# A change to a kernel

A Trainium2 kernel in Tile. Each change is traced through the code before it is run; then its result is given, and at the end why.

## The inputs

The reference program's inputs, by name, type and shape:

~~~text
x: float32 [1, 512, 512]
ctx_1024: float32 [1, 8192, 512]
itok_BxS_0_4095: int32 [1, 512]
itok_BxS2_1_4095: int32 [1, 8192]
L0_xattn_W_q: float32 [512, 512]
L0_xattn_b_q: float32 [512]
L0_xattn_W_kv: float32 [512, 1024]
L0_xattn_b_kv: float32 [1024]
L0_xattn_W_o: float32 [512, 512]
L0_xattn_b_o: float32 [512]
L0_attn_w_qkv: float32 [512, 1536]
L0_attn_w_o: float32 [512, 512]
L0_attn_log_scale: float32 [16]
L0_ffn_router_w: float32 [32, 512]
L0_ffn_router_bias: float32 [32]
L0_ffn_gate_w: float32 [32, 128, 512]
L0_ffn_up_w: float32 [32, 128, 512]
L0_ffn_down_w: float32 [32, 512, 128]
L0_ffn_sgate_w: float32 [512, 512]
L0_ffn_sup_w: float32 [512, 512]
L0_ffn_sdown_w: float32 [512, 512]
~~~

## The kernel

This version passes the check below. Parts that the changes do not touch are left out, as marked.

~~~python
import numpy as np
import concourse.bass as bass
import concourse.bacc as _bacc
import concourse.tile as tile
from concourse import mybir
from concourse.bass_utils import run_bass_kernel_spmd
F32 = mybir.dt.float32
F32R = mybir.dt.float32r
F16 = mybir.dt.float16
I32 = mybir.dt.int32
U32 = mybir.dt.uint32
AF = mybir.ActivationFunctionType
ALU = mybir.AluOpType
AX = mybir.AxisListType
PSUM = bass.MemoryType.PSUM
ENGINES = {mybir.EngineType.PE}
DRAM = bass.MemoryType.DRAM
# ... lines 18 to 21 left out
BT = 256
NB = T2 // BT
E = 32
SCALE = float(1.0 / np.sqrt(32.0))
MROW = 64.0
TWO_PI_1 = 6.28125
TWO_PI_2 = float(np.floor((2 * np.pi - TWO_PI_1) * 2.0**20) / 2.0**20)
TWO_PI_3 = float(np.float32(2 * np.pi - TWO_PI_1 - TWO_PI_2))
INV_2PI = float(np.float32(1 / (2 * np.pi)))
MAGIC = 12582912.0
PI_LO = 3.1415925
HALF_PI = float(np.float32(np.pi / 2))
LN2_HI = 0.693359375
LN2_LO = float(np.float32(np.log(2.0) - 0.693359375))
ZEROS_IM = (14.134725142, 21.022039639, 25.01085758, 30.424876126, 32.935061588, 37.586178159,
            40.918719012, 43.327073281, 48.005150881, 49.773832478, 52.970321478, 56.446247697,
            59.347044003, 60.831778525, 65.112544048, 67.079810529)
C_ID = 0
C_EJ = 128
# ... lines 41 to 47 stand in the diff
    c[:, C_ID:C_ID + 128] = np.eye(128)
    m = np.arange(32)
    for j in range(4):
        c[:, C_EJ + 32 * j:C_EJ + 32 * j + 32] = (m % 4 == j)[None, :]
        c[:, C_SEL + 128 * j:C_SEL + 128 * j + 128] = p[:, None] == (32 * (p // 32) + j)[None, :]
    rope = np.float32(1) / (10000.0 ** (np.arange(0, 32, 2) / 32)).astype(np.float32)
    gamma = np.asarray(ZEROS_IM, np.float32)
    c[:, C_FREQ] = rope[p % 16]
# ... lines 56 to 62 stand in the diff
    r = np.zeros((4, 8192), np.float16)
    r[2:4] = MROW
    return r
# ... lines 66 to 71 stand in the diff
    def __init__(self, pool, bufs):
        self.pool, self.bufs = pool, bufs
    def tile(self, shape, dtype, **kw):
        kw.setdefault("bufs", self.bufs)
        return self.pool.tile(shape, dtype, **kw)
class Kernel:
    def __init__(self, tc, nc, t, nb=NB, dbg=None):
        self.tc, self.nc, self.t, self.nb, self.dbg = tc, nc, t, nb, dbg or {}
        self.limit = 1.0e30
    def pool(self, name, bufs=1, side="left", space=None):
        kw = {} if space is None else {"space": space}
        return self.tc.tile_pool(name=name, bufs=bufs, side=side, reuse_waits="tile", **kw)
    def split(self, hi, lo, src, lo_eng=None, hi_eng=None):
        nc = self.nc
        if hi_eng is None:
            nc.scalar.copy(hi, src)
        else:
            hi_eng.tensor_copy(hi, src)
        (lo_eng or nc.vector).tensor_tensor(lo, src, hi if hi.dtype == F16 else hi.bitcast(F32), ALU.subtract)
    def mm3(self, out, terms, start=True, stop=True):
        n = len(terms)
        for i, (lh, ll, rh, rl) in enumerate(terms):
            self.nc.tensor.matmul(out, lh, rh, start=start and i == 0, stop=False)
            self.nc.tensor.matmul(out, lh, rl, start=False, stop=False)
            self.nc.tensor.matmul(out, ll, rh, start=False, stop=stop and i == n - 1)
    def sincos(self, cos, sin, ang, pool, tag, n, eng):
        nc = self.nc
        k = pool.tile([128, n], F32, tag=tag, name="sc_k")
        hp = self.cst[:, C_FREQ + 2:C_FREQ + 3]
        eng.tensor_scalar(k[:], ang, INV_2PI, MAGIC, ALU.mult, ALU.add)
        eng.tensor_scalar(k[:], k[:], MAGIC, None, ALU.subtract)
        for c in (TWO_PI_1, TWO_PI_2, TWO_PI_3):
            eng.scalar_tensor_tensor(ang, k[:], -c, ang, ALU.mult, ALU.add)
# ... lines 105 to 109 left out
    def ln_stats(self, xs, pool):
        nc = self.nc
        n = len(xs)
        mv = pool.tile([128, n, 2], F32, tag="ln_mv", name="ln_mv", bufs=2)
        for i, x in enumerate(xs):
            st = pool.tile([128, 6], F32, tag="ln_st", name="ln_st", bufs=2)
            nc.vector.bn_stats(st[:], x)
            nc.vector.bn_aggr(mv[:, i, :], st[:])
        v = pool.tile([128, 3, n], F32, tag="ln_v", name="ln_v", bufs=2)
        v, y, w = v[:, 0, :], v[:, 1, :], v[:, 2, :]
        nc.vector.tensor_scalar(v, mv[:, :, 1], 1e-5, None, ALU.add)
        nc.vector.tensor_scalar(y.bitcast(I32), v.bitcast(I32), 1, None, ALU.logical_shift_right)
        nc.vector.tensor_scalar(y.bitcast(I32), y.bitcast(I32), -1.0, float(0x5F3759DF), ALU.mult, ALU.add)
        for _ in range(4):
            nc.vector.tensor_tensor(w, y, y, ALU.mult)
            nc.vector.scalar_tensor_tensor(w, w, -0.5, v, ALU.mult, ALU.mult)
            nc.vector.scalar_tensor_tensor(y, w, 1.5, y, ALU.add, ALU.mult)
        return [(mv[:, i, 0:1], y[:, i:i + 1]) for i in range(n)]
    def lnT_chunk(self, c, xh, xl, x, pool, psum, tag, stats=None):
        nc = self.nc
        xn = pool.tile([128, 512], F32, tag="xn", name="xn", bufs=2)
        mean, rstd = stats or self.ln_stats([x], pool)[0]
        nc.vector.tensor_scalar(xn[:], x, mean, rstd, ALU.subtract, ALU.mult)
        ps = psum.tile([128, 4, 128], F32, tag=tag, name="lnT")
        for kc in range(4):
# ... lines 135 to 146 left out
        ps = pool.tile([128, 512], F32, tag="proj", name="kps")
# ... lines 148 to 150 left out
    def krot(self, kab, cs, out, n=BT):
        for _ in self.krot_steps(kab, cs, out, n):
            pass
    def krot_steps(self, kab, cs, out, n=BT):
# ... lines 155 to 157 left out
        t1 = self.kpool.tile([128, 2, 2, n], F32, tag="t1", name="t1")
        t2 = self.kpool.tile([128, 2, 2, n], F32, tag="t2", name="t2")
# ... lines 160 to 166 left out
        hl = self.kpool.tile([128, 2, 2, 2, n], F16, tag="hl", name="hl", bufs=2)
# ... lines 168 to 170 left out
        for g in range(2):
            nc.sync.dma_start(out[:, g], hl[:, g].rearrange("p a b n -> p (a b) n"))
    def stack(self, src, dst, order, heads=slice(0, 16)):
        v = src.rearrange("(h i) x t -> x i h t", i=16)
        for r, x in enumerate(order):
# ... lines 176 to 180 left out
    def load_cs(self, b, eng=None):
        cs = self.cpool.tile([128, 2, BT], F32, tag="cs", name="cs", bufs=3)
        for g in range(8):
            (eng or self.nc.gpsimd).dma_start(cs[16 * g:16 * g + 16, :, :], self.cs16[:, :, b * BT:(b + 1) * BT])
        return cs
    def vpiece(self, c, cc, half, st):
        hi, lo = c
        if half == 0:
            st[cc] = st["pool"].tile([128, 512], F32, tag="proj", name="vps")
        ps, t = st[cc], slice(cc * 128, cc * 128 + 128)
        self.mm3(ps[:], [(hi[:, kc, t], lo[:, kc, t], self.wv[0][:, kc, :], self.wv[1][:, kc, :])
                         for kc in ((0, 1), (2, 3))[half]], start=half == 0, stop=half == 1)
        if half == 1:
            v = self.vpool.tile([128, 512], F32, tag="v", name="v", bufs=8)
            self.nc.scalar.copy(v[:], ps[:])
            st.setdefault("v", []).append(v)
    def build(self):
        tc, nc, t = self.tc, self.nc, self.t
        with (self.pool("top") as top, tc.tile_pool(name="dram", bufs=1, space=DRAM) as dpool):
            self.dpool = dpool
            cst = top.tile([128, C_END], F32, name="cst")
            nc.scalar.dma_start(cst[:], t["cst"])
            self.cst = cst
            self.ident = cst[:, C_ID:C_ID + 128]
# ... lines 205 to 211 stand in the diff
            self.xattn()
# ... lines 213 to 223 stand in the diff
                nc.vector.tensor_copy(flag[:], gs[0:1, :])
            ok = nc.values_load(flag[0:1, 0:1], min_val=0, max_val=1,
                                skip_runtime_bounds_check_because="the flag is the result of a comparison")
            with tc.If(ok == 0):
                self.xattn_general()
                self.attn(True)
                self.ffn()
    def load_split(self, pool, staging, name, tag, lo_eng=None, n=512, pieces=1, hi_eng=None):
# ... lines 232 to 236 left out
        for i in range(pieces):
            s = slice(i * step, (i + 1) * step)
            raw = staging[0].tile([128, step, n], F32, tag=staging[1], name=name + "_raw", bufs=staging[2])
# ... lines 240 to 242 left out
    def xattn(self):
# ... lines 244 to 246 left out
        att = left.__enter__()
        right = [self.pool("proj", side="right")]
        self.wp = self.cpool = self.kpool = wp = right[0].__enter__()
        self.vpool = att
        qst = att.tile([128, 16, 512], F16, name="qst")
        ksts = [att.tile([128, 16, BT], F16, name=f"kst{i}") for i in range(3)]
        self.cpool = _Bufs(wp, 2)
        with self.pool("pro") as pro, self.pool("prop", 4, space=PSUM) as prop:
            pos = pro.tile([128, 1280], I32, tag="s4", name="pos")
            nc.gpsimd.dma_start(pos[:, 0:768], t["ypos"][0:1, 0:768].to_broadcast([128, 768]))
            nc.gpsimd.dma_start(pos[:, 768:1280], t["xpos"].to_broadcast([128, 512]))
# ... lines 258 to 270 left out
            xh = pro.tile([128, 4, 512], F32R, tag="s6", name="xh")
            xl = pro.tile([128, 4, 512], F32R, tag="s7", name="xl")
# ... lines 273 to 276 left out
            csa = pro.tile([128, 2, 1280], F32, tag="s2", name="csa")
# ... lines 278 to 326 left out
        with self.pool("loop") as lp:
# ... lines 328 to 332 left out
            spp = spc.__enter__()
# ... lines 334 to 354 left out
            for b in range(nb):
# ... lines 356 to 372 left out
                for u in range(8):
                    cc, j = divmod(u, 4)
# ... lines 375 to 428 left out
    def norm_split(self, pvo, psl, pool, psum, tag, bv, k):
        nc = self.nc
        oh = pool.tile([128, 4, 512], F32R, tag="oh", name="oh")
# ... lines 432 to 457 left out
        for kc in range(4):
# ... lines 459 to 463 left out
    def tables(self, pool):
        nc, t = self.nc, self.t
        pos = pool.tile([128, 1024], I32, tag="s3", name="cpos")
# ... lines 467 to 470 left out
        cs = pool.tile([128, 2, 1024], F32, tag="s6", name="ccs")
# ... lines 472 to 476 left out
        apos = pool.tile([128, 512], F32, tag="xn", name="apos", bufs=2)
        nc.gpsimd.dma_start(apos[:], t["cst2"])
# ... lines 479 to 481 left out
        for g in range(2):
            nc.vector.tensor_scalar(ang[:, g, :], apos[:], self.cst[:, C_FREQ + 1:C_FREQ + 2], es[:, g:g + 1],
                                    ALU.mult, ALU.mult)
        cs = pool.tile([128, 2, 1024], F32, tag="s7", name="acs_sb")
        self.sincos(cs[:, 0, :], cs[:, 1, :], ang[:].rearrange("p g t -> p (g t)"), pool, "s3", 1024, nc.vector)
        nc.gpsimd.dma_start(self.acs[:].rearrange("p (c g) t -> p c (g t)", c=2), cs[:])
    def oproj_chunk(self, c, OT, w, res, out, psum, tag):
        oh, ol = OT
        ps = psum.tile([128, 512], F32, tag=tag, name="o")
        q = slice(c * 128, c * 128 + 128)
        self.mm3(ps[:], [(oh[:, j, q], ol[:, j, q], w[0][:, j, :], w[1][:, j, :]) for j in range(4)])
        self.nc.vector.tensor_tensor(out, ps[:], res, ALU.add)
    def oln(self, OT, w, res, xh, xl, pool, psum):
        for c in range(4):
            self.oproj_chunk(c, OT, w, res[:, c, :], res[:, c, :], psum, "o")
            self.lnT_chunk(c, xh, xl, res[:, c, :], pool, psum, "tr")
    def attn(self, gen):
        tc, nc, t = self.tc, self.nc, self.t
        xpc = self.pool("xp")
        xp = xpc.__enter__()
        self.xpc = xpc
        atc = self.pool("at")
        at = atc.__enter__()
        x = xp.tile([128, 4, 512], F32, name="xres")
        bo = xp.tile([128, 512], F32, name="bo")
        nc.sync.dma_start(x[:], t["x"])
        nc.sync.dma_start(bo[:], t["bo"].to_broadcast([128, 512]))
# ... lines 509 to 515 stand in the diff
        mask, id16 = mk[:, 0:128], mk[:, 128:256]
        qst = at.tile([128, 16, 512], F16, name="qst2")
# ... lines 518 to 529 stand in the diff
            for g in range(2):
                ps = {}
                for w in range(2):
                    ps[w] = psp.tile([128, 2, 512], F32, tag="qk", name="qk")
                for half in range(2):
                    tk = slice(half * 256, half * 256 + 256)
                    for w in range(2):
                        for ab in range(2):
                            o = w * 512 + (g * 2 + ab) * 128
                            self.mm3(ps[w][:, ab, tk], [(wh[:, kc, o:o + 128], wl[:, kc, o:o + 128],
                                                         xh[:, kc, tk], xl[:, kc, tk]) for kc in range(4)])
# ... lines 541 to 558 stand in the diff
                for h in range(16):
                    for qc in range(4):
                        n = 128 * (qc + 1)
                        q = slice(qc * 128, qc * 128 + 128)
                        ps = gmp.tile([128, 512], F32, tag="proj", name="m2ps")
                        nc.tensor.matmul(ps[:, :n], qst[0:96, h, q], kst[0:96, h, :n], start=True, stop=True)
                        nc.vector.tensor_reduce(m[:, qc, h:h + 1], ps[:, :n], AX.X, ALU.max)
                self.put_rows(m, qst, gm, gmp)
        at2c = self.pool("at2")
# ... lines 568 to 574 stand in the diff
                q0 = c * 128
                P = at2.tile([128, 4, 512], F32, tag="P2", name="P2", bufs=2)
                for jj in range(4):
                    h = 4 * j + jj
                    if c == 0 and not gen:
                        ps = spp.tile([128, 512], F32, tag="s", name="ref2")
                        nc.tensor.matmul(ps[96:97, :], kst[0:96, h, 0:1], qst[0:96, h, :], start=True, stop=True,
                                         tile_position=(0, 96))
                        if jj % 2:
                            nc.vector.tensor_scalar(qst[96:97, h, :], ps[96:97, :], -1.0 / MROW, None, ALU.mult)
                        else:
                            nc.scalar.activation(qst[96:97, h, :], ps[96:97, :], AF.Copy, scale=-1.0 / MROW)
                    ps = spp.tile([128, 512], F32, tag="s", name="s2")
                    nc.tensor.matmul(ps[:, q0:], kst[0:98, h, q0:q0 + 128], qst[0:98, h, q0:], start=True, stop=False)
# ... lines 589 to 600 stand in the diff
                    nc.tensor.matmul(pv[32 * jj:32 * jj + 32, q0:], vs[:, c, 128 * j + 32 * jj:128 * j + 32 * jj + 32],
                                     P[:, jj, q0:], start=c == 0, stop=c == 3)
                a = acc[:, 4 * j:4 * j + 4, q0:]
                if c == 0:
                    nc.vector.tensor_copy(a, P[:, :, q0:])
                else:
                    nc.vector.tensor_tensor(a, a, P[:, :, q0:], ALU.add)
                if c == 3:
                    nc.scalar.copy(pvo[:, j, :], pv[:])
            def l_unit(j):
                for c in range(4):
                    nc.tensor.matmul(psl[32 * c:32 * c + 32, :], self.cst[:, C_EJ + 32 * j:C_EJ + 32 * j + 32],
                                     acc[:, 4 * j + c, :], start=j == 0, stop=j == 3)
            prev, pv = None, {}
            for j in range(4):
# ... lines 616 to 626 stand in the diff
                        l_unit(j - 1)
                    prev = (j, c, P, pv[j])
            pv_unit(*prev)
            l_unit(3)
            self.OT = self.norm_split(pvo, psl, self.ow, spp, "s", None, None if gen else 1)
        at2c.__exit__(None, None, None)
        atc.__exit__(None, None, None)
    def open_o(self, name):
        self.owc = self.pool("ow_" + name, side="right")
        self.ow = self.owc.__enter__()
        self.wo = self.load_split(self.ow, (self.ow, "st", 2), name, "wo", self.nc.gpsimd, pieces=4, hi_eng=self.nc.vector)
    def open_qkv(self):
        self.wqc = self.pool("wqkv", side="right")
        self.aw = self.wqc.__enter__()
    def put_rows(self, m, qst, pool, psum):
        nc = self.nc
        mt = psum.tile([128, 512], F32, tag="proj", name="mt")
        for qc in range(4):
            nc.tensor.transpose(mt[0:16, qc * 128:qc * 128 + 128], m[:, qc, :], self.ident)
        mh = pool.tile([16, 2, 512], F16, tag="mh", name="mh")
        nc.vector.tensor_scalar(mh[:, 0, :], mt[0:16, :], -1.0 / MROW, None, ALU.mult)
        nc.vector.scalar_tensor_tensor(mh[:, 1, :], mt[0:16, :], -1.0 / MROW, mh[:, 0, :], ALU.mult, ALU.subtract)
        md = self.dpool.tile([16, 2, 512], F16, tag="md", name="md")
        nc.sync.dma_start(md[:], mh[:])
        nc.sync.dma_start(qst[96:98, :, :], md[:].rearrange("h r q -> r h q"))
    def xattn_general(self):
        tc, nc, t = self.tc, self.nc, self.t
        with (self.pool("gatt") as gp, self.pool("genp", 2, space=PSUM) as pp):
            self.kpool = self.vpool = gp
            self.cpool = _Bufs(gp, 1)
            qst = gp.tile([128, 16, 512], F16, name="gqst")
            kst = gp.tile([128, 16, BT], F16, name="gkst")
            self.stack(self.qd[:], qst, QORDER)
            nc.sync.dma_start(kst[96:98, :, :], t["rows"][2:4, 0:4096].rearrange("o (h q) -> o h q", q=BT))
# ... lines 661 to 667 left out
            def keys(b):
                raw = self.cpool.tile([128, 4, BT], F32, tag="raw", name="raw")
                nc.sync.dma_start(raw[:], t["ctx"][bass.ds(b * 128, 128), :, :])
                cs = self.cpool.tile([128, 2, BT], F32, tag="cs", name="cs")
# ... lines 672 to 695 left out
            with tc.For_i(0, self.nb, 1) as b:
# ... lines 697 to 702 left out
                for j in range(4):
                    pv = pp.tile([128, 512], F32, tag="gpv", name="gpv")
                    for cc in range(2):
                        P = gp.tile([128, 4, 512], F32, tag="P", name="gP")
                        for jj in range(4):
                            ps = pp.tile([128, 512], F32, tag="proj", name="gs")
                            nc.tensor.matmul(ps[:], kst[0:98, 4 * j + jj, cc * 128:cc * 128 + 128],
                                             qst[0:98, 4 * j + jj, :], start=True, stop=True)
                            nc.scalar.activation(P[:, jj, :], ps[:], AF.Exp, scale=SCALE)
                        for jj in range(4):
                            o = 128 * j + 32 * jj
                            nc.tensor.matmul(pv[32 * jj:32 * jj + 32, :], st["v"][cc][:, o:o + 32], P[:, jj, :],
                                             start=cc == 0, stop=cc == 1)
                        for jj in range(4):
                            nc.tensor.matmul(psl[32 * jj:32 * jj + 32, :],
                                             self.cst[:, C_EJ + 32 * j:C_EJ + 32 * j + 32], P[:, jj, :],
                                             start=cc == 0 and j == 0, stop=cc == 1 and j == 3)
                    nc.vector.tensor_tensor(pvo[:, j, :], pvo[:, j, :], pv[:], ALU.add)
                nc.vector.tensor_tensor(pls[:], pls[:], psl[:], ALU.add)
            wkc.__exit__(None, None, None)
            self.open_qkv()
            self.open_o("wo")
            self.load_qkv()
            self.OT = self.norm_split(pvo, pls, self.ow, pp, "proj", self.bv, None)
    def exp_exact(self, out, x, pool):
# ... lines 728 to 731 left out
        nc.vector.tensor_scalar(k[:], x[:], float(np.float32(1 / np.log(2.0))), MAGIC, ALU.mult, ALU.add)
        nc.vector.tensor_scalar(k[:], k[:], MAGIC, None, ALU.subtract)
        nc.vector.scalar_tensor_tensor(r[:], k[:], -LN2_HI, x[:], ALU.mult, ALU.add)
        nc.vector.scalar_tensor_tensor(r[:], k[:], -LN2_LO, r[:], ALU.mult, ALU.add)
        co = [1 / 5040, 1 / 720, 1 / 120, 1 / 24, 1 / 6, 0.5, 1.0]
        nc.vector.tensor_scalar(out[:], r[:], 1 / 40320, co[0], ALU.mult, ALU.add)
        for c in co[1:] + [1.0]:
            nc.vector.tensor_tensor(out[:], out[:], r[:], ALU.mult)
            nc.vector.tensor_scalar(out[:], out[:], c, None, ALU.add)
        nc.vector.tensor_scalar(k[:], k[:], 127.0, 8388608.0, ALU.add, ALU.mult)
# ... lines 742 to 747 stand in the diff
        with (self.pool("ff") as ff, self.pool("ffw", 2) as fw,
              self.pool("ffp", 2, space=PSUM) as fp):
            xh = ff.tile([128, 4, 512], F32R, name="xh3")
            xl = ff.tile([128, 4, 512], F32R, name="xl3")
            self.oln(self.OT, self.wo, x, xh, xl, ff, fp)
            self.owc.__exit__(None, None, None)
            if "x2" in self.dbg:
                nc.sync.dma_start(self.dbg["x2"], x[:])
            rw = ff.tile([128, 4, 32], F32, name="rw")
            nc.sync.dma_start(rw[:], t["rw"])
            rb = ff.tile([128, 32], F32, name="rb")
            nc.sync.dma_start(rb[:], t["rb"].to_broadcast([128, 32]))
            xt = ff.tile([128, 4, 512], F32, name="xt3")
            nc.vector.tensor_tensor(xt[:], xh[:].bitcast(F32), xl[:].bitcast(F32), ALU.add)
            W = ff.tile([128, 4, 32], F32, name="W")
            wd = self.dpool.tile([32, 512], F32, tag="wd", name="wd")
            wt = ff.tile([32, 512], F32, name="wt")
            for c in range(4):
                q = slice(c * 128, c * 128 + 128)
                ps = fp.tile([128, 512], F32, tag="tr", name="rps")
                for kc in range(4):
                    nc.tensor.matmul(ps[:, :32], xt[:, kc, q], rw[:, kc, :], start=kc == 0, stop=kc == 3)
                lg = ff.tile([128, 32], F32, tag="lg", name="lg", bufs=2)
                nc.vector.tensor_tensor(lg[:], ps[:, :32], rb[:], ALU.add)
                m8 = ff.tile([128, 8], F32, tag="m8", name="m8", bufs=2)
                i8 = ff.tile([128, 8], U32, tag="i8", name="i8", bufs=2)
                f8 = ff.tile([128, 8], F32, tag="f8", name="f8", bufs=2)
                sm = ff.tile([128, 4], F32, tag="sm", name="sm", bufs=2)
                nc.vector.tensor_reduce(sm[:, 0:1], lg[:], AX.X, ALU.max)
                nc.vector.tensor_scalar(sm[:, 0:1], sm[:, 0:1], -1.0, None, ALU.mult)
                ex = ff.tile([128, 32], F32, tag="ex", name="ex", bufs=2)
                nc.scalar.activation(ex[:], lg[:], AF.Exp, bias=sm[:, 0:1], accum_out=sm[:, 1:2])
                nc.vector.reciprocal(sm[:, 1:2], sm[:, 1:2])
# ... lines 781 to 788 left out
                iota = self.cst[:, C_IOTA:C_IOTA + 32]
                tmp = ff.tile([128, 32], F32, tag="tmp", name="tmp", bufs=2)
# ... lines 791 to 802 left out
            for e in range(-4, E):
                first, last = e == -4, e == E - 1
                wgt = fw.tile([128, 3, 512], F32, tag="ew", name="ew")
                nc.sync.dma_start(wgt[:], t["we"][e] if e >= 0 else t["ws"][e + 4])
                wh = fw.tile([128, 3, 512], F32R, tag="ewh", name="ewh")
                wl = fw.tile([128, 3, 512], F32R, tag="ewl", name="ewl")
                for i in range(3):
                    self.split(wh[:, i, :], wl[:, i, :], wgt[:, i, :])
                gu = []
# ... lines 812 to 816 left out
                sg = fw.tile([128, 512], F32, tag="sg", name="sg")
                nc.scalar.activation(sg[:], gu[0][:], AF.Silu)
                hh = fw.tile([128, 512], F32, tag="hh", name="hh")
                nc.vector.tensor_tensor(hh[:], gu[1][:], sg[:], ALU.mult)
                if e >= 0:
                    wb = fw.tile([128, 512], F32, tag="wb", name="wb")
                    nc.sync.dma_start(wb[:], wd[e:e + 1, :].to_broadcast([128, 512]))
                    nc.vector.tensor_tensor(hh[:], hh[:], wb[:], ALU.mult)
                hi = fw.tile([128, 512], F32R, tag="hi", name="hi")
                lo = fw.tile([128, 512], F32R, tag="lo", name="lo")
                self.split(hi[:], lo[:], hh[:])
                for c in range(4):
                    q = slice(c * 128, c * 128 + 128)
                    self.mm3(outs[c][:], [(hi[:, q], lo[:, q], wh[:, 2, :], wl[:, 2, :])], start=first, stop=last)
            for c in range(4):
                o = fw.tile([128, 512], F32, tag="o", name="o")
                nc.vector.tensor_tensor(o[:], outs[c][:], x[:, c, :], ALU.add)
                nc.sync.dma_start(t["out"][c * 128:c * 128 + 128, :], o[:])
            foc.__exit__(None, None, None)
        self.xpc.__exit__(None, None, None)
def _perm_half(w):
    return w.reshape(w.shape[:-1] + (2, 8, 2, 16)).swapaxes(-3, -2).reshape(w.shape)
def _perm_pair(w):
    a = w.reshape(w.shape[:-1] + (2, 8, 16, 2))
    return np.moveaxis(a, -1, -3).reshape(w.shape)
def _kc(w):
    return np.ascontiguousarray(w.reshape(4, 128, w.shape[-1]).transpose(1, 0, 2))
def layout(x, ctx_1024, itok_BxS_0_4095, itok_BxS2_1_4095, L0_xattn_W_q, L0_xattn_b_q, L0_xattn_W_kv,
# ... lines 845 to 847 left out
    a = np.asarray
    wkv, bkv, wqkv = a(L0_xattn_W_kv), a(L0_xattn_b_kv), a(L0_attn_w_qkv)
    col = lambda v: a(v).reshape(4, 128).T
    g, u, d = a(L0_ffn_gate_w), a(L0_ffn_up_w), a(L0_ffn_down_w)
    sg, su, sd = (a(v).reshape(-1, 512) for v in (L0_ffn_sgate_w, L0_ffn_sup_w, L0_ffn_sdown_w))
    def ex(w):
        return w.reshape(w.shape[0], 128, 4, 128).transpose(0, 3, 2, 1).reshape(w.shape[0], 128, 512)
# ... lines 855 to 861 stand in the diff
        "xpos": a(itok_BxS_0_4095).reshape(1, S), "ypos": a(itok_BxS2_1_4095).reshape(8, 1024),
        "wq": _kc(_perm_half(a(L0_xattn_W_q))), "wk": _kc(_perm_half(wkv[:, :512])), "wv": _kc(wkv[:, 512:]),
        "xb": np.ascontiguousarray(np.concatenate([col(_perm_half(bkv[:512])), col(_perm_half(a(L0_xattn_b_q))),
                                                   col(bkv[512:])], 1)),
        "wo": _kc(a(L0_xattn_W_o)), "bo": a(L0_xattn_b_o).reshape(1, 512),
        "wqkv": _kc(np.concatenate([_perm_pair(wqkv[:, :512]), _perm_pair(wqkv[:, 512:1024]), wqkv[:, 1024:]], 1)),
        "wao": _kc(a(L0_attn_w_o)),
        "ls": np.ascontiguousarray(np.repeat(a(L0_attn_log_scale).reshape(2, 8), 16, axis=1).T),
        "rw": _kc(np.ascontiguousarray(a(L0_ffn_router_w).T)), "rb": a(L0_ffn_router_bias).reshape(1, 32),
        "we": np.ascontiguousarray(we), "ws": np.ascontiguousarray(ws),
    }
def kernel(**inputs):
    arrays = layout(**inputs)
    nc = _bacc.Bacc("TRN2", target_bir_lowering=False, num_devices=1)
    t = {n: nc.dram_tensor(n, a.shape, mybir.dt.from_np(a.dtype), kind="ExternalInput").ap()
         for n, a in arrays.items()}
    t["out"] = nc.dram_tensor("out", (S, D), F32, kind="ExternalOutput").ap()
# ... lines 879 to 882 left out
    return np.asarray(res.results[0]["out"]).reshape(1, S, D)
~~~

## The check

Each version is built for the chip and then run in the instruction-level simulator with its race detector on. The run must end, and the outputs must be finite and agree with the reference within bounds. A version can fail by a data race, a semaphore race, a deadlock, NaN or inf, wrong values, a read of memory that it has not written, or a refusal by the build. The simulator fills memory that was never written with NaN and refuses most reads of bytes that still belong to an earlier tile. Tile gives a tile its slot at its first write; tiles of one tag take their slots in the order in which the code first writes them, while other ready work may be reordered; a deadlock over slots is found when the kernel is built.

## Change 1, to the kernel above

~~~diff
--- before.py
+++ after.py
@@ -41,7 +41,16 @@
 C_SEL = C_EJ + 128
 C_FREQ = C_SEL + 512
 C_IOTA = C_FREQ + 4
-C_END = C_IOTA + 32
+C_ALT = C_IOTA + 32
+C_PART = C_ALT + 32
+C_END = C_PART + 4
+NFLOAT = 8
+NSLOT = E + NFLOAT
+R_LT = 0
+R_ONE = 128
+R_SLOT = 256
+R_TOK = 384
+R_END = 388
 def _consts():
     c = np.zeros((128, C_END), np.float32)
     p = np.arange(128)
@@ -56,7 +65,17 @@
     c[:, C_FREQ + 1] = (np.float32(1.0) / (gamma / gamma[0]))[p % 16]
     c[:, C_FREQ + 2] = HALF_PI
     c[:, C_IOTA:C_IOTA + 32] = np.arange(32)[None, :]
+    c[:, C_ALT:C_ALT + 32] = (E - 1) * 128 - 128 * np.arange(32)[None, :]
+    c[:, C_PART] = p
     return c
+def _route():
+    p = np.arange(128)
+    r = np.zeros((128, R_END), np.float16)
+    r[:, R_LT:R_LT + 128] = p[:, None] < p[None, :]
+    r[:, R_ONE:R_ONE + 128] = 1
+    r[:, R_SLOT:R_SLOT + 128] = p[None, :] + 1
+    r[:, R_TOK:R_TOK + 4] = p[:, None] + 128 * np.arange(4)[None, :]
+    return r
 def _consts2():
     return np.ascontiguousarray(np.broadcast_to(np.arange(512, dtype=np.float32), (128, 512)))
 def _rows():
@@ -66,6 +85,9 @@
 def _mask():
     p = np.arange(128)
     return np.concatenate([np.where(p[:, None] > p[None, :], -30000.0, 0.0), np.eye(128)], 1).astype(np.float16)
+RING = 8
+ORDER = ([("s", 0), ("s", 1)] + [("e", i) for i in range(E)] + [("f", i) for i in range(NFLOAT)]
+         + [("s", 2), ("s", 3)])
 KORDER = (0, 1, 2, 3, 0, 1)
 QORDER = (0, 1, 0, 1, 2, 3)
 class _Bufs:
@@ -205,7 +227,7 @@
             self.bias = top.tile([128, 12], F32, name="bias")
             nc.scalar.dma_start(self.bias[:], t["xb"])
             self.bk, self.bq, self.bv = self.bias[:, 0:4], self.bias[:, 4:8], self.bias[:, 8:12]
-            self.good = top.tile([128, 2], F32, name="good")
+            self.good = top.tile([128, 3], F32, name="good")
             self.qd = dpool.tile([256, 4, 512], F16, name="qd")
             self.cs16 = dpool.tile([16, 2, T2], F32, name="cs16")
             self.acs = dpool.tile([128, 4, 512], F32, name="acs")
@@ -213,11 +235,11 @@
             if "stop" in self.dbg:
                 return
             self.attn(False)
-            self.ffn()
+            self.moe()
             flag = top.tile([1, 1], I32, name="flag")
             with self.pool("fin") as fin, self.pool("finp", space=PSUM) as finp:
                 gs = fin.tile([128, 1], F32, name="gs")
-                nc.vector.tensor_tensor(gs[:], self.good[:, 0:1], self.good[:, 1:2], ALU.min)
+                nc.vector.tensor_reduce(gs[:], self.good[:], AX.X, ALU.min)
                 ps = finp.tile([128, 512], F32, name="gps")
                 nc.tensor.transpose(ps[0:1, 0:128], gs[:], self.ident)
                 nc.vector.tensor_reduce(gs[0:1, :], ps[0:1, 0:128], AX.X, ALU.min)
@@ -509,7 +531,9 @@
         for c in range(4):
             nc.gpsimd.tensor_tensor(x[:, c, :], x[:, c, :], bo[:], ALU.add)
         self.x = x
-        cs = at.tile([128, 4, 512], F32, name="cs2")
+        aqc = self.pool("atq")
+        aq = aqc.__enter__()
+        cs = aq.tile([128, 4, 512], F32, name="cs2")
         nc.sync.dma_start(cs[:], self.acs[:])
         mk = at.tile([128, 256], F16, name="mk")
         nc.sync.dma_start(mk[:], t["mask"])
@@ -518,12 +542,12 @@
         kst = at.tile([128, 16, 512], F16, name="kst2")
         nc.sync.dma_start(qst[97:98, :, :], t["rows"][0:1, :].rearrange("o (h q) -> o h q", q=512))
         nc.sync.dma_start(kst[96:98, :, :], t["rows"][2:4, :].rearrange("o (h q) -> o h q", q=512))
-        xh = at.tile([128, 4, 512], F32R, name="xh2")
-        xl = at.tile([128, 4, 512], F32R, name="xl2")
+        xh = aq.tile([128, 4, 512], F32R, name="xh2")
+        xl = aq.tile([128, 4, 512], F32R, name="xl2")
         vs = at.tile([128, 4, 512], F32, name="v2")
         wh, wl = self.wqkv
         with self.pool("atps", 2, space=PSUM) as psp:
-            self.oln(self.OT, self.wo, x, xh, xl, at, psp)
+            self.oln(self.OT, self.wo, x, xh, xl, aq, psp)
             if "x1" in self.dbg and not gen:
                 nc.sync.dma_start(self.dbg["x1"], x[:])
             self.owc.__exit__(None, None, None)
@@ -541,18 +565,29 @@
                 cos = cs[:, g:g + 1, :].to_broadcast([128, 2, 512])
                 sin = cs[:, 2 + g:3 + g, :].to_broadcast([128, 2, 512])
                 for w in range(2):
-                    t1 = at.tile([128, 2, 512], F32, tag="t1", name="t1")
-                    t2 = at.tile([128, 2, 512], F32, tag="t2", name="t2")
+                    t1 = aq.tile([128, 2, 512], F32, tag="t1", name="t1")
+                    t2 = aq.tile([128, 2, 512], F32, tag="t2", name="t2")
                     nc.vector.tensor_tensor(t1[:], ps[w][:], cos, ALU.mult)
                     nc.vector.tensor_tensor(t2[:], ps[w][:], sin, ALU.mult)
                     nc.vector.tensor_tensor(t1[:, 0, :], t1[:, 0, :], t2[:, 1, :], ALU.subtract)
                     nc.vector.tensor_tensor(t1[:, 1, :], t1[:, 1, :], t2[:, 0, :], ALU.add)
-                    hl = at.tile([128, 2, 2, 512], F16, tag="hl2", name="hl2", bufs=2)
+                    hl = aq.tile([128, 2, 2, 512], F16, tag="hl2", name="hl2", bufs=2)
                     nc.scalar.copy(hl[:, 0], t1[:])
                     nc.vector.tensor_tensor(hl[:, 1], t1[:], hl[:, 0], ALU.subtract)
                     sd = self.dpool.tile([128, 4, 512], F16, name=f"sd{w}{g}{gen}")
                     nc.sync.dma_start(sd[:], hl[:].rearrange("p a b n -> p (a b) n"))
                     self.stack(sd[:], (qst, kst)[w], (QORDER, KORDER)[w], slice(8 * g, 8 * g + 8))
+            for c in range(4):
+                ps = psp.tile([128, 512], F32, tag="o", name="v2ps")
+                q = slice(c * 128, c * 128 + 128)
+                self.mm3(ps[:], [(xh[:, kc, q], xl[:, kc, q], wh[:, kc, 1024:1536], wl[:, kc, 1024:1536])
+                                 for kc in range(4)])
+                nc.vector.tensor_copy(vs[:, c, :], ps[:])
+        aqc.__exit__(None, None, None)
+        self.wqc.__exit__(None, None, None)
+        if not gen:
+            self.open_ring()
+        self.open_o("wao")
         if gen:
             with self.pool("gmax", 1) as gm, self.pool("gmaxp", 2, space=PSUM) as gmp:
                 m = gm.tile([128, 4, 16], F32, name="m2")
@@ -568,7 +603,7 @@
         at2 = at2c.__enter__()
         acc = at2.tile([128, 16, 512], F32, name="acc2")
         pvo = at2.tile([128, 4, 512], F32, name="pvo2")
-        with (self.pool("s2", 3, space=PSUM) as spp, self.pool("v2p", 2, space=PSUM) as vpp,
+        with (self.pool("s2", 5, space=PSUM) as spp,
               self.pool("pv2", 2, space=PSUM) as pvp, self.pool("psl2", 1, space=PSUM) as plp):
             psl = plp.tile([128, 512], F32, name="psl2")
             def s_unit(j, c):
@@ -589,12 +624,6 @@
                     nc.tensor.matmul(ps[:, q0:q0 + 128], id16, mask, start=False, stop=True)
                     nc.scalar.activation(P[:, jj, q0:], ps[:, q0:], AF.Exp, scale=SCALE)
                 return P
-            def v_unit(c):
-                ps = vpp.tile([128, 512], F32, tag="v", name="v2ps")
-                q = slice(c * 128, c * 128 + 128)
-                self.mm3(ps[:], [(xh[:, kc, q], xl[:, kc, q], wh[:, kc, 1024:1536], wl[:, kc, 1024:1536])
-                                 for kc in range(4)])
-                nc.vector.tensor_copy(vs[:, c, :], ps[:])
             def pv_unit(j, c, P, pv):
                 q0 = c * 128
                 for jj in range(4):
@@ -616,11 +645,6 @@
                 pv[j] = pvp.tile([128, 512], F32, tag="pv", name="pv2")
                 for c in range(4):
                     P = s_unit(j, c)
-                    if j == 0:
-                        v_unit(c)
-                        if c == 3:
-                            self.wqc.__exit__(None, None, None)
-                            self.open_o("wao")
                     if prev is not None:
                         pv_unit(*prev)
                     if c == 1 and j:
@@ -742,6 +766,251 @@
         ki = pool.tile(shp, I32, name="ex_ki")
         nc.vector.tensor_copy(ki[:], k[:])
         nc.vector.tensor_tensor(out[:], out[:], ki[:].bitcast(F32), ALU.mult)
+    def open_ring(self):
+        self.rgc = self.pool("ring", side="right")
+        self.rg = self.rgc.__enter__()
+        self.ring = {}
+        self.wq_next = 0
+        for _ in range(RING):
+            self.next_weights()
+    def next_weights(self):
+        i = self.wq_next
+        if i >= len(ORDER):
+            return
+        self.wq_next += 1
+        w = self.rg.tile([128, 3, 512], F32, tag="ew", name="ew", bufs=RING)
+        kind, e = ORDER[i]
+        if kind == "f":
+            self.nc.gpsimd.indirect_dma_start(
+                w[:].rearrange("p i n -> p (i n)"), None, self.t["we"].rearrange("e p i n -> (e p) (i n)"),
+                bass.IndirectOffsetOnAxis(ap=self.fidx[:, e:e + 1], axis=0))
+        else:
+            self.nc.sync.dma_start(w[:], self.t["we" if kind == "e" else "ws"][e])
+        self.ring[kind, e] = w
+    def moe(self):
+        tc, nc, t = self.tc, self.nc, self.t
+        x = self.x
+        od = self.dpool.tile([NSLOT * 128, 512], F32, name="od")
+        xd = self.dpool.tile([512, 512], F32, name="xd")
+        IO = bass.IndirectOffsetOnAxis
+        with self.pool("mo") as mo, self.pool("mop", 2, space=PSUM) as mp:
+            rw = mo.tile([128, 4, 32], F32, name="rw")
+            nc.sync.dma_start(rw[:], t["rw"])
+            rb = mo.tile([128, 32], F32, name="rb")
+            nc.sync.dma_start(rb[:], t["rb"].to_broadcast([128, 32]))
+            rt = mo.tile([128, R_END], F16, name="rt")
+            nc.sync.dma_start(rt[:], t["route"])
+            xt = mo.tile([128, 4, 512], F32, name="xt3")
+            lg = mo.tile([128, 4, 32], F32, name="lg")
+            for c in range(4):
+                q = slice(c * 128, c * 128 + 128)
+                self.oproj_chunk(c, self.OT, self.wo, x[:, c, :], x[:, c, :], mp, "a")
+                xn = mo.tile([128, 512], F32, tag="xn", name="xn3", bufs=2)
+                mean, rstd = self.ln_stats([x[:, c, :]], mo)[0]
+                nc.vector.tensor_scalar(xn[:], x[:, c, :], mean, rstd, ALU.subtract, ALU.mult)
+                nc.sync.dma_start(xd[q, :], xn[:])
+                ps = mp.tile([128, 4, 128], F32, tag="b", name="lnT3")
+                for kc in range(4):
+                    nc.tensor.transpose(ps[:, kc, :], xn[:, kc * 128:(kc + 1) * 128], self.ident)
+                nc.scalar.copy(xt[:, :, q], ps[:])
+                ps = mp.tile([128, 512], F32, tag="c", name="rps")
+                for kc in range(4):
+                    nc.tensor.matmul(ps[:, :32], xt[:, kc, q], rw[:, kc, :], start=kc == 0, stop=kc == 3)
+                nc.vector.tensor_tensor(lg[:, c, :], ps[:, :32], rb[:], ALU.add)
+            self.owc.__exit__(None, None, None)
+            if "x2" in self.dbg:
+                nc.sync.dma_start(self.dbg["x2"], x[:])
+            order = tc.manual_schedule()
+            order.__enter__()
+            B3 = [128, 4, 32]
+            bc = lambda v: v.unsqueeze(2).to_broadcast(B3)
+            sm = mo.tile([128, 3, 4], F32, name="sm")
+            m8 = mo.tile([128, 4, 8], F32, name="m8")
+            i8 = mo.tile([128, 4, 8], U32, name="i8")
+            f8 = mo.tile([128, 4, 8], F32, name="f8")
+            nc.vector.tensor_reduce(sm[:, 0, :], lg[:], AX.X, ALU.max)
+            nc.vector.tensor_tensor(lg[:], lg[:], bc(sm[:, 0, :]), ALU.subtract)
+            nc.scalar.activation(lg[:], lg[:], AF.Exp)
+            nc.vector.tensor_reduce(sm[:, 1, :], lg[:], AX.X, ALU.add)
+            nc.vector.reciprocal(sm[:, 1, :], sm[:, 1, :])
+            nc.vector.tensor_tensor(lg[:], lg[:], bc(sm[:, 1, :]), ALU.mult)
+            for c in range(4):
+                nc.vector.max(m8[:, c, :], lg[:, c, :])
+                nc.vector.max_index(i8[:, c, :], m8[:, c, :], lg[:, c, :])
+            nc.vector.tensor_copy(f8[:], i8[:])
+            oh = mo.tile([128, 4, 4, 32], F32, name="oh")
+            iota = self.cst[:, C_IOTA:C_IOTA + 32]
+            B4 = [128, 4, 4, 32]
+            nc.vector.tensor_tensor(oh[:], iota.unsqueeze(1).unsqueeze(1).to_broadcast(B4),
+                                    f8[:, :, 0:4].unsqueeze(3).to_broadcast(B4), ALU.is_equal)
+            M = mo.tile([128, 4, 32], F32, name="M")
+            nc.vector.tensor_reduce(M[:], oh[:].rearrange("p c k e -> p c e k"), AX.X, ALU.add)
+            M16 = mo.tile([128, 4, 32], F16, name="M16")
+            nc.vector.tensor_copy(M16[:], M[:])
+            pos = mp.tile([128, 512], F32, tag="c", name="pos")
+            cnt = pos[:, 128:160]
+            ones, lt = rt[:, R_ONE:R_ONE + 128], rt[:, R_LT:R_LT + 128]
+            for c in range(4):
+                for cc in range(c + 1):
+                    nc.tensor.matmul(pos[:, c * 32:c * 32 + 32], lt if cc == c else ones, M16[:, cc, :],
+                                     start=cc == 0, stop=cc == c)
+            for c in range(4):
+                nc.tensor.matmul(cnt, ones, M16[:, c, :], start=c == 0, stop=c == 3)
+            posv = pos[:, 0:128].rearrange("p (c e) -> p c e", e=32)
+            P1 = mo.tile([128, 4, 32], F32, name="P1")
+            nc.vector.scalar_tensor_tensor(P1[:], posv, 1.0, M[:], ALU.add, ALU.mult)
+            slots = rt[:, R_SLOT:R_SLOT + 128]
+            ixp = mp.tile([128, 512], F32, tag="c", name="ixp")
+            idx = mo.tile([128, NSLOT], I32, name="idx")
+            def dispatch(i, n=1):
+                for s in range(i, i + n):
+                    o = mo.tile([128, 4, 128], F16, tag="o1", name="o1", bufs=3)
+                    for c in range(4):
+                        src = P1[:, c, s:s + 1] if s < E else self.fl[:, c, s - E:s - E + 1]
+                        nc.vector.tensor_scalar(o[:, c, :], slots, src, None, ALU.is_equal)
+                    for c in range(4):
+                        nc.tensor.matmul(ixp[:, s:s + 1], o[:, c, :], rt[:, R_TOK + c:R_TOK + c + 1],
+                                         start=c == 0, stop=c == 3)
+                nc.vector.tensor_copy(idx[:, i:i + n], ixp[:, i:i + n])
+                for s in range(i, i + n):
+                    xg[s] = mo.tile([128, 512], F32, tag="xg", name="xg", bufs=4)
+                    nc.gpsimd.indirect_dma_start(xg[s][:], None, xd[:], IO(ap=idx[:, s:s + 1], axis=0))
+            def floats():
+                pad = mo.tile([128, 2, 48], F32, name="pad")
+                nc.gpsimd.memset(pad[:], 0.0)
+                X = mo.tile([128, 4, 32], F32, name="X")
+                xx, base, ba = X[:, 0, :], X[:, 1, :], X[:, 2, :]
+                nc.vector.tensor_scalar(xx, cnt, 128.5, None, ALU.is_gt)
+                for v in (256.5, 384.5):
+                    nc.vector.scalar_tensor_tensor(xx, cnt, v, xx, ALU.is_gt, ALU.add)
+                nc.vector.tensor_copy(pad[:, 0, 16:48], xx)
+                a = 0
+                for sh in (1, 2, 4, 8, 16):
+                    nc.vector.tensor_tensor(pad[:, 1 - a, 16:48], pad[:, a, 16:48], pad[:, a, 16 - sh:48 - sh], ALU.add)
+                    a = 1 - a
+                incl = pad[:, a, 16:48]
+                nc.vector.tensor_scalar(self.good[:, 2:3], incl[:, 31:32], NFLOAT + 0.5, None, ALU.is_lt)
+                nc.vector.tensor_tensor(base, incl, xx, ALU.subtract)
+                nc.vector.scalar_tensor_tensor(ba, base, 128.0, self.cst[:, C_ALT:C_ALT + 32], ALU.mult, ALU.add)
+                slot = mo.tile([128, 4, 32], F32, name="slot")
+                nc.vector.scalar_tensor_tensor(slot[:], posv, 127.5, ba.unsqueeze(1).to_broadcast(B3),
+                                               ALU.is_gt, ALU.mult)
+                nc.vector.tensor_tensor(slot[:], slot[:], posv, ALU.add)
+                e128 = X[:, 3, :]
+                nc.vector.tensor_scalar(e128, iota, 128.0, None, ALU.mult)
+                nc.vector.tensor_tensor(slot[:], slot[:], e128.unsqueeze(1).to_broadcast(B3), ALU.add)
+                EF = mo.tile([128, NFLOAT, 32], F32, name="EF")
+                E2 = mo.tile([128, NFLOAT, 32], F32, name="E2")
+                F3 = [128, NFLOAT, 32]
+                fn = iota[:, 0:NFLOAT].unsqueeze(2).to_broadcast(F3)
+                nc.vector.tensor_tensor(EF[:], base.unsqueeze(1).to_broadcast(F3), fn, ALU.is_le)
+                nc.vector.tensor_tensor(E2[:], incl.unsqueeze(1).to_broadcast(F3), fn, ALU.is_gt)
+                nc.vector.tensor_tensor(EF[:], EF[:], E2[:], ALU.mult)
+                nc.vector.tensor_tensor(E2[:], EF[:], e128.unsqueeze(1).to_broadcast(F3), ALU.mult)
+                fi = mo.tile([128, 2, NFLOAT], F32, name="fi")
+                nc.vector.tensor_reduce(fi[:, 0, :], E2[:], AX.X, ALU.add)
+                self.fidx = mo.tile([128, NFLOAT], I32, name="fidx")
+                nc.vector.tensor_scalar(self.fidx[:], fi[:, 0, :], self.cst[:, C_PART:C_PART + 1], None, ALU.add)
+                nc.vector.tensor_scalar(fi[:, 1, :], iota[:, 0:NFLOAT], 128.0, 128.0 * E, ALU.mult, ALU.add)
+                sl1 = mo.tile([128, 4, 32], F32, name="sl1")
+                nc.vector.scalar_tensor_tensor(sl1[:], slot[:], 1.0, M[:], ALU.add, ALU.mult)
+                tmp = mo.tile([128, 4, NFLOAT, 32], F32, name="ftmp")
+                F4 = [128, 4, NFLOAT, 32]
+                nc.vector.tensor_tensor(tmp[:], sl1[:].unsqueeze(2).to_broadcast(F4),
+                                        EF[:].unsqueeze(1).to_broadcast(F4), ALU.mult)
+                self.fl = mo.tile([128, 4, NFLOAT], F32, name="fl")
+                nc.vector.tensor_reduce(self.fl[:], tmp[:], AX.X, ALU.add)
+                nc.vector.tensor_tensor(self.fl[:], self.fl[:],
+                                        fi[:, 1:2, :].to_broadcast([128, 4, NFLOAT]), ALU.subtract)
+                tm = tmp[:, :, 0:4, :]
+                nc.vector.tensor_tensor(tm, oh[:], slot[:].unsqueeze(2).to_broadcast(B4), ALU.mult)
+                gs = mo.tile([128, 4, 4], F32, name="gslot")
+                nc.vector.tensor_reduce(gs[:], tm, AX.X, ALU.add)
+                nc.vector.tensor_scalar(gs[:], gs[:], 0.0, NSLOT * 128.0 - 1, ALU.max, ALU.min)
+                self.gidx = mo.tile([128, 4, 4], I32, name="gidx")
+                nc.vector.tensor_copy(self.gidx[:], gs[:])
+                nc.vector.tensor_reduce(sm[:, 2, :], m8[:, :, 0:4], AX.X, ALU.add)
+                nc.vector.tensor_scalar(sm[:, 2, :], sm[:, 2, :], 1e-12, None, ALU.max)
+                nc.vector.reciprocal(sm[:, 2, :], sm[:, 2, :])
+                nc.vector.tensor_tensor(m8[:], m8[:], sm[:, 2, :].unsqueeze(2).to_broadcast([128, 4, 8]), ALU.mult)
+            def shared(k, first, last):
+                w = self.ring["s", k]
+                gu = [mp.tile([128, 512], F32, tag="a", name="sg"), mp.tile([128, 512], F32, tag="a", name="su")]
+                for i in range(2):
+                    for kc in range(4):
+                        nc.tensor.matmul(gu[i][:], w[:, i, kc * 128:kc * 128 + 128], xt[:, kc, :],
+                                         start=kc == 0, stop=kc == 3)
+                h = mo.tile([128, 512], F32, tag="sh", name="sh", bufs=2)
+                nc.scalar.activation(h[:], gu[0][:], AF.Silu)
+                nc.vector.tensor_tensor(h[:], h[:], gu[1][:], ALU.mult)
+                for c in range(4):
+                    ps = mp.tile([128, 512], F32, tag="b", name="sd")
+                    nc.tensor.matmul(ps[:], h[:, c * 128:c * 128 + 128], w[:, 2, :], start=True, stop=True)
+                    nc.vector.tensor_tensor(x[:, c, :], x[:, c, :], ps[:], ALU.add)
+            xg, xT, hh, hT = {}, {}, {}, {}
+            def transp(i):
+                ps = mp.tile([128, 4, 128], F32, tag="a", name="xTp")
+                for kc in range(4):
+                    nc.tensor.transpose(ps[:, kc, :], xg[i][:, kc * 128:kc * 128 + 128], self.ident)
+                xT[i] = mo.tile([128, 4, 128], F32, tag="xT", name="xT", bufs=3)
+                nc.scalar.copy(xT[i][:], ps[:])
+            def wts(i):
+                return self.ring[("e", i) if i < E else ("f", i - E)]
+            def gateup(i):
+                w = wts(i)
+                ps = mp.tile([128, 2, 128], F32, tag="b", name="gu")
+                for kc in range(4):
+                    nc.tensor.matmul(ps[:], xT[i][:, kc, :], w[:, 0:2, kc * 128:kc * 128 + 128],
+                                     start=kc == 0, stop=kc == 3)
+                hh[i] = mo.tile([128, 128], F32, tag="hh", name="hh", bufs=2)
+                nc.scalar.activation(hh[i][:], ps[:, 0, :], AF.Silu)
+                nc.vector.tensor_tensor(hh[i][:], hh[i][:], ps[:, 1, :], ALU.mult)
+            def htr(i):
+                ps = mp.tile([128, 512], F32, tag="c", name="hTp")
+                nc.tensor.transpose(ps[:, 0:128], hh[i][:], self.ident)
+                hT[i] = mo.tile([128, 128], F32, tag="hT", name="hT", bufs=2)
+                nc.vector.tensor_copy(hT[i][:], ps[:, 0:128])
+            def down(i):
+                ps = mp.tile([128, 512], F32, tag="d", name="dn")
+                nc.tensor.matmul(ps[:], hT[i][:], wts(i)[:, 2, :], start=True, stop=True)
+                o = mo.tile([128, 512], F32, tag="ot", name="ot", bufs=3)
+                nc.scalar.copy(o[:], ps[:])
+                nc.sync.dma_start(od[i * 128:i * 128 + 128, :], o[:])
+                self.next_weights()
+            shared(0, True, False)
+            self.next_weights()
+            dispatch(0, 2)
+            floats()
+            dispatch(2, 2)
+            shared(1, False, False)
+            self.next_weights()
+            transp(0)
+            transp(1)
+            for i in range(NSLOT):
+                gateup(i)
+                if i + 2 < NSLOT:
+                    transp(i + 2)
+                if i + 4 < NSLOT:
+                    dispatch(i + 4)
+                if i:
+                    down(i - 1)
+                htr(i)
+            down(NSLOT - 1)
+            gk = {}
+            for c in range(4):
+                for k in range(4):
+                    gk[c, k] = mo.tile([128, 512], F32, tag="gk", name="gk", bufs=8)
+                    nc.gpsimd.indirect_dma_start(gk[c, k][:], None, od[:], IO(ap=self.gidx[:, c, k:k + 1], axis=0))
+            shared(2, False, False)
+            shared(3, False, True)
+            for c in range(4):
+                for k in range(4):
+                    nc.vector.scalar_tensor_tensor(x[:, c, :], gk[c, k][:], m8[:, c, k:k + 1], x[:, c, :],
+                                                   ALU.mult, ALU.add)
+                nc.sync.dma_start(t["out"][c * 128:c * 128 + 128, :], x[:, c, :])
+            order.__exit__(None, None, None)
+        self.rgc.__exit__(None, None, None)
+        self.xpc.__exit__(None, None, None)
     def ffn(self):
         tc, nc, t = self.tc, self.nc, self.t
         x = self.x
@@ -855,7 +1124,7 @@
     we = np.stack([ex(g), ex(u), d.transpose(0, 2, 1)], 2)
     ws = np.stack([ex(sg.reshape(4, 128, 512)), ex(su.reshape(4, 128, 512)), sd.T.reshape(4, 128, 512)], 2)
     return {
-        "cst": _consts(), "cst2": _consts2(), "rows": _rows(), "mask": _mask(),
+        "cst": _consts(), "cst2": _consts2(), "rows": _rows(), "mask": _mask(), "route": _route(),
         "x": _kc(a(x)[0]),
         "ctx": np.ascontiguousarray(a(ctx_1024)[0].reshape(NB, BT, 4, 128).transpose(0, 3, 2, 1)
                                     .reshape(NB * 128, 4, BT)),
~~~

### Trace

1. The diff, hunk by hunk.
   - Constants: `C_ALT`, `C_PART`, NSLOT = 40, and a float16 `route` input.
   - `RING = 8`, and `ORDER` with 2 + 32 + 8 + 2 = 44 entries.
   - `good` grows to three columns, `ffn()` becomes `moe()`, and the flag is reduced over three columns.
   - `attn`: `cs`, `xh`, `xl`, `t1`, `t2` and `hl` move to pool `atq`. The V projection moves ahead of its close, under tag "o". Then `wqc` closes, the ring opens and `open_o("wao")` runs.
   - PSUM pool "s2" goes from 3 to 5 bufs, and "v2p" goes.
   - `open_ring`, `next_weights` and `moe` are new. `moe` has PSUM tags a, b, c, d with 2 bufs each, SBUF tags xg, xT, hh, hT, ot, o1 and gk, DRAM tiles `od` and `xd`, and a `manual_schedule` region.

2. Constants. C_END = 128 + 128 + 512 + 4 + 32 + 32 + 4 = 840. R_TOK values reach 127 + 384 = 511 and R_SLOT values reach 128, both exact in float16. Every column of `_route` up to 388 is filled or zero.

3. Does the V projection read live data? `vs` belongs to `at`, while `xh`, `xl` and `wh` are read before `aqc.__exit__` and `wqc.__exit__`. Tags o and tr take 2 banks each and qk takes 2 x 2, so 8 in all. Later 5 + 2 + 1 = 8. On the right side `ow_wo` closes, then `wqkv`, then ring and `ow_wao` open, and they close in reverse. On the left, `aq` closes before `at2` opens. With `gen` true no ring is opened, and of the pools that `attn` leaves open `ffn` closes `owc` and `xpc`. This closes.

4. Space in late `attn`: the left side loses about 44 KiB (8 + 16 + 8 + 8 + 4 of xn) and the right side gains 8 x 6 = 48 KiB of ring. Growth is small.

5. Routing numbers. `lt[k,m] = k < m` as stationary gives an exclusive prefix count, and earlier chunks add through `ones`. For an expert with 130 tokens, xx = 1. A token at pos 129 gets slot 128e + 129 + 128·base + 31·128 − 128e = (32 + base)·128 + 1, the second row of its float. `fl` turns that into 2, which matches R_SLOT column 1. `EF` is base <= f < incl, so `fidx` = 128e + p. An unused float selects expert 0. Empty slots gather token 0. All 40 blocks of `od` are written, so `od` holds no unwritten row when gathered.

6. Who writes `pad` before the shifts read it? The gpsimd memset covers both halves, and each shift reads one half and writes the other. `good[:, 2:3]` is written in `floats` before the flag. `scalar_tensor_tensor` on `cnt` and `posv` takes only one tensor from PSUM, which the Trainium skill page on PSUM permits. Broadcasts such as F4 keep three free dimensions. These close.

7. PSUM accumulation. `pos` column groups finish one after another, and so do the one-column groups of `ixp`. The PSUM page states that `first_mm` clears bits and leaves data, so completed columns survive the next start. Copies to `idx` read completed columns. The DVE read and the PE write in the same bank are ordered by Tile's bank tracking.

8. Ring. The initial eight loads are s0, s1, e0..e5. After shared(0) index 8 (e6) takes s0's slot, and after shared(1) e7 takes s1's. After down(i) index 10 + i takes the slot of index 2 + i, which is slot i's own weights. At i = 0 that is e8 over e0, at i = 24 it is f0 over e24, and at i = 33 it is s3 over f1. The last reader of the displaced tile always stands earlier in the text, and `fidx` is written long before f0. No stall.

9. Slot lifetimes in the 40-trip loop. `xg` has 4: at i = 0, dispatch(4) needs the slot of xg[0], read by transp(0) earlier. At i = 35, dispatch(39) needs xg[35], read at trip 33. `xT` has 3: transp(i + 2) needs the slot of xT[i − 1], read by gateup(i − 1). `hh` and `hT` with 2 are released one trip earlier. Tag a in `shared` holds exactly two tiles.

10. Tag c: does `ixp`, alive until dispatch(39), block the `hTp` tiles? `pos` and `ixp` hold both slots. hTp(0) takes the slot of `pos`, last read in `floats`. hTp(1) needs a free slot: hTp(0) has been copied to `hT`, so its slot is free again while `ixp` keeps the other. Slots come from a free pool, so no cycle forms.

11. Tag gk. The text is `gk[c, k] = mo.tile([128, 512], F32, tag="gk", name="gk", bufs=8)` inside c = 0..3, k = 0..3, each followed at once by its gather. That is 16 first writes on 8 slots.
    - Gathers (0,0) to (1,3) take slots 0 to 7.
    - Gather (2,0), the ninth, needs the release of gk[0,0].
    - The only reader of gk[0,0] is the `scalar_tensor_tensor` in the last loop, written after all 16 gathers and after shared(2) and shared(3).

12. Can that reader go ahead of the ninth gather? On separate engines it could: gpsimd would stall while DVE went on. But the region stands between `order = tc.manual_schedule()` and `order.__exit__`, and `__exit__` comes after the final loop. Under the ordinary scheduler other ready work could be moved up, which would hide this. If the written order is kept, the ninth gather must receive a slot before the releasing reads are placed, and the release can never come first. Every other tag (steps 8 to 10) has its release earlier in the text; only gk does not. Whether the region fixes one order or only each engine's own is not in the printed lines.

13. Remaining: x is stored per chunk after its four adds, and the pools close in order. Shared weights s2 and s3 are loaded after down(32) and down(33), before their use.

14. Weighing. The arithmetic, ring and PSUM use close. The one open place is the ninth gk gather, whose slot is released only by reads written after it inside the manually ordered region. If the written order binds across engines, the build finds a slot deadlock on every attempt; if it binds per engine, the version passes. The forecast leans to deadlock, with real uncertainty.

Verdict before the run: it deadlocks (chance of passing: 42 in 100).

### Result

The version passed the check.

## Why change 1 passed

A near version deadlocked:

~~~text
DeadlockException: Deadlock detected!
Tile ixp_10475 (needed by I-10509, InstMatmult from kernel.py::872) is waiting for a slot of tag 'c' of pool 'mop' (bufs=2); all of that tag's slots are held by cnt_10458, pos_10457.
Tile ew_10631 (needed by I-10632, InstDMACopy from kernel.py::788) is waiting for a slot of tag 'ew' (without tag= or offset=, a tile's tag is its name) of pool 'ring' (bufs=8); all of that tag's slots are held by ew_10502, ew_9691, ew_9693, ew_9695, ew_9697, ew_9699, ew_9701, ew_9703.
If the tiles on a line above must be live at the same time, raise bufs= for their tag or give some of them another tag.
  line 1148, in kernel: with tile.TileContext(nc) as tc:
~~~

From that version to this one:

~~~diff
--- before.py
+++ after.py
@@ -849,5 +849,5 @@
             nc.vector.tensor_copy(M16[:], M[:])
             pos = mp.tile([128, 512], F32, tag="c", name="pos")
-            cnt = mp.tile([128, 512], F32, tag="c", name="cnt")
+            cnt = pos[:, 128:160]
             ones, lt = rt[:, R_ONE:R_ONE + 128], rt[:, R_LT:R_LT + 128]
             for c in range(4):
@@ -856,5 +856,5 @@
                                      start=cc == 0, stop=cc == c)
             for c in range(4):
-                nc.tensor.matmul(cnt[:, 0:32], ones, M16[:, c, :], start=c == 0, stop=c == 3)
+                nc.tensor.matmul(cnt, ones, M16[:, c, :], start=c == 0, stop=c == 3)
             posv = pos[:, 0:128].rearrange("p (c e) -> p c e", e=32)
             P1 = mo.tile([128, 4, 32], F32, name="P1")
@@ -881,7 +881,7 @@
                 X = mo.tile([128, 4, 32], F32, name="X")
                 xx, base, ba = X[:, 0, :], X[:, 1, :], X[:, 2, :]
-                nc.vector.tensor_scalar(xx, cnt[:, 0:32], 128.5, None, ALU.is_gt)
+                nc.vector.tensor_scalar(xx, cnt, 128.5, None, ALU.is_gt)
                 for v in (256.5, 384.5):
-                    nc.vector.scalar_tensor_tensor(xx, cnt[:, 0:32], v, xx, ALU.is_gt, ALU.add)
+                    nc.vector.scalar_tensor_tensor(xx, cnt, v, xx, ALU.is_gt, ALU.add)
                 nc.vector.tensor_copy(pad[:, 0, 16:48], xx)
                 a = 0
~~~

The tightest place is PSUM tag "c", with two slots. `dispatch(0, 2)` first writes `ixp` before `floats()` makes its reads of the counts and positions. The line `cnt = pos[:, 128:160]` keeps the counts in the bank of `pos`, so `ixp` gets the second slot.

In the near version `cnt` was its own tile. The message names `pos_10457` and `cnt_10458` as holders and `ixp_10475` as waiting. The code closes the cycle: the `ixp` matmul needs a slot that the reads in `floats()` release, and on the Vector engine those stand behind `nc.vector.tensor_copy(idx[:, i:i + n], ixp[:, i:i + n])`, which needs that matmul. The `ew_10631` line is likely a consequence: a ring load waiting for weights whose readers in `shared(1)` stand behind the stuck matmul.

The deciding rule is two slots for tag "c", taken at first write and freed after the tile's last use, in a region that keeps each engine's written order; the first write comes from the stated checker rules and the two slots from the message. Sharing the bank is safe for the values: each `start` follows finished column groups, and the Trainium skill's PSUM page says `first_mm` clears bits, not data. Later, `hTp` can use the slot of `pos` once `floats()` has read it.

On a chip. No chip run of this version is shown, and a pass in the simulator leaves that open.

The trace in hindsight. The forecast went wrong at step 12. It took `order = tc.manual_schedule()` as possibly fixing one order across all engines, and step 14 leaned on that. The gathers run on the Pool queue. The reads `gk[c, k][:], m8[:, c, k:k + 1]` run on the Vector engine, behind only `shared(2)` and `shared(3)`, which need no later gather. The first release therefore needs nothing from the ninth gather, and following each engine's queue shows no cycle. The near message agrees: a sync-queue load was also at its slot wait while the earlier PE instruction was stuck, which likely means per-engine order.

Step 10 counted `pos` and `ixp` correctly but started at `hTp`. It never asked what `cnt` would need before `dispatch(0, 2)`, so it passed the tightest point without naming the line that holds it. Step 7 left the `cnt` group out of its PSUM check; it too starts after the `pos` groups finish. Step 9 says `hh` and `hT` are both released one trip earlier; that is true of `hT`, read by `down(i - 2)` in trip i - 1, but `hh[i - 2]` is already released by `htr(i - 2)` two trips earlier, so its conclusion stands. The other counts hold.

To carry over. When code inside a manually ordered region adds tiles to a tag, list the live tiles at each first write, then follow the releasing read along its own engine's queue: it is a deadlock only if that queue waits, directly or through other engines, on the blocked write or on work that stands behind it.
